# A change to a kernel

A Trainium2 kernel in raw Bass. Each change is traced through the code before it is run; then its result is given, and at the end why.

## The inputs

The reference program's inputs, by name, type and shape:

~~~text
x: float32 [16, 128, 512]
ctx_1024: float32 [16, 128, 256]
fside_BxSx2_0: float32 [16, 128, 2]
L0_xattn_Wq: float32 [512, 512]
L0_xattn_Wkv: float32 [256, 1024]
L0_xattn_Wout: float32 [512, 512]
L0_xattn_bout: float32 [512]
L0_ffn_gate_w: float32 [16, 512]
L0_ffn_bias: float32 [16]
L0_ffn_shared_w1: float32 [352, 512]
L0_ffn_shared_w3: float32 [352, 512]
L0_ffn_shared_w2: float32 [512, 352]
L0_ffn_w1: float32 [16, 352, 512]
L0_ffn_w3: float32 [16, 352, 512]
L0_ffn_w2: float32 [16, 512, 352]
~~~

## The kernel

This version passes the check below. Parts that the changes do not touch are left out, as marked.

~~~python
from contextlib import ExitStack
from math import pi
import concourse.bass as bass
from concourse import mybir
F32 = mybir.dt.float32
F16 = mybir.dt.float16
U32 = mybir.dt.uint32
I32 = mybir.dt.int32
ACT = mybir.ActivationFunctionType
ALU = mybir.AluOpType
AX_X = mybir.AxisListType.X
P = 128
B = 16
DIM, CTX_DIM = 512, 256
KC, KCC = DIM // P, CTX_DIM // P
HEADS, HD = 32, 16
PAIRS = HEADS // 2
STACK = 4 * HD
CH = 4
NCH = HEADS // CH
HALF = HEADS // 2
RING = 4
PLACED = 8
SUB = 2
COUNTED, TABLED = 5, 11
ROT = HD // 2
E, TOPK = 16, 2
INNER = 352
W13 = 2 * INNER
ICH = [(0, P), (P, P), (2 * P, INNER - 2 * P)]
T = B * P
GROUPS = B * TOPK
LEAST = (T * TOPK) // (SUB * P)
TILES = LEAST + E - 1
SUBS = SUB * TILES
SHARED = B // SUB
# ... lines 37 to 55 left out
def build(nc, x, ctxT, pos, wq, wkv, wo, bout, gateT, gbias, s13, s2, e13, e2, out):
    with ExitStack() as stack:
        def sb(name, shape, dt=F32):
            return stack.enter_context(nc.sbuf_tensor(name, shape, dt))
        def ps(name, shape, dt=F32):
            return stack.enter_context(nc.psum_tensor(name, shape, dt))
        def sem(name):
            return stack.enter_context(nc.semaphore(name))
        xn2_dram = nc.dram_tensor("xn2_dram", [T, 2 * DIM], F16, kind="Internal").ap()
        xn2T_dram = nc.dram_tensor("xn2T_dram", [T, 2 * DIM], F16, kind="Internal").ap()
        stream = sb("stream", [P, B, DIM])
# ... lines 67 to 69 left out
        parts = used_twice[:, 8 * DIM:12 * DIM].bitcast(F16).rearrange("p (h k) -> p h k", k=STACK)
# ... lines 71 to 77 left out
        ident16 = sb("ident16", [P, P], F16)
        before = sb("before", [P, P], F16)
        ones16 = sb("ones16", [P, P], F16)
# ... lines 81 to 86 left out
        ctx_sb = sb("ctx_sb", [P, 2, KCC, P])
# ... lines 88 to 92 left out
        rot = sb("rot", [P, 2 * DIM])
        swp = sb("swp", [P, 2 * DIM])
        used_twice_too = sb("used_twice_too", [P, 10 * DIM])
        kT = used_twice_too[:, 4 * DIM:6 * DIM].bitcast(F16).rearrange("p (m t) -> p m t", t=P)
        qT = used_twice_too[:, 8 * DIM:10 * DIM].bitcast(F16).rearrange("p (m t) -> p m t", t=P)
# ... lines 98 to 100 left out
        negmax = sb("negmax", [P, 2, STACK], F16)
        negmaxT = sb("negmaxT", [P, P], F16)
# ... lines 103 to 150 left out
        w13 = sb("w13", [P, 2, KC, W13])
        w2 = sb("w2", [P, 2, len(ICH), DIM])
# ... lines 153 to 159 left out
        def split_in(words):
            at = words.bitcast(F16)
            return (at[:, 0:2 * KC * W13].rearrange("p (a c n) -> p a c n", a=2, c=KC),
                    at[:, 2 * KC * W13:].rearrange("p (a c n) -> p a c n", a=2, c=len(ICH)))
        split = {0: split_in(used_twice_too[:, 0:each]), 1: split_in(used_twice[:, each:2 * each]),
                 "shared": split_in(used_twice[:, 0:each])}
        xe = sb("xe", [P, 2, 2, DIM], F16)
        xeT = sb("xeT", [P, 2, 2, KC, P], F16)
        act_g = sb("act_g", [P, INNER])
        hidden = sb("hidden", [P, len(ICH) * P])
        hiddenT = sb("hiddenT", [P, 2, len(ICH), P], F16)
        xn2_parts = sb("xn2_parts", [P, 2, 2, DIM], F16)
# ... lines 172 to 184 stand in the diff
        p_table = p_v[:, 0:2 * SUBS]
        w_o = sem("w_o"); w_hi = sem("w_hi"); w_lo = sem("w_lo"); ctx_hi = sem("ctx_hi"); ctx_lo = sem("ctx_lo"); w_q = sem("w_q"); w_kv = sem("w_kv"); w_late = sem("w_late"); w_shared = sem("w_shared")
        x_early = sem("x_early"); x_late = sem("x_late"); pos_loaded = sem("pos_loaded")
        ctx_loaded = sem("ctx_loaded")
        cleared = sem("cleared"); ident_ready = sem("ident_ready"); consts = sem("consts"); zeroed = sem("zeroed")
        trig = sem("trig"); sines = sem("sines"); rot_setup = sem("rot_setup"); tables_ready = sem("tables_ready"); w_bout = sem("w_bout");
        ln1_step = sem("ln1_step"); rstd1_ready = sem("rstd1_ready")
        xnT_done = sem("xnT_done"); xnT_hi = sem("xnT_hi"); xnT_lo = sem("xnT_lo")
        q_done = sem("q_done"); k_done = sem("k_done"); v_done = sem("v_done"); v_ready = sem("v_ready")
# ... lines 194 to 203 stand in the diff
        shifted = sem("shifted"); exp_ready = sem("exp_ready")
        pv_done = sem("pv_done"); summed_v_kept = sem("summed_v_kept"); recip_ready = sem("recip_ready")
        spread_done = sem("spread_done"); attn_ready = sem("attn_ready")
# ... lines 207 to 210 left out
        xn2_stored = sem("xn2_stored"); xn2T_stored = sem("xn2T_stored"); gate_done = sem("gate_done"); logits_kept = sem("logits_kept")
# ... lines 212 to 218 left out
        hi13 = sem("hi13"); lo13 = sem("lo13")
        hi2 = sem("hi2"); lo2 = sem("lo2")
        sems = TileSems(sem)
        out_stored = sem("out_stored"); y_added = sem("y_added")
        x_t = x.rearrange("b p d -> p b d")
        block = stack.enter_context(nc.Block())
# ... lines 225 to 234 stand in the diff
            def step(b, par):
                def on(d, part, *args):
                    if isinstance(b, int) and b + d == 0 and part in ahead:
                        return
                    if not isinstance(b, int) or 0 <= b + d < B:
                        part(b + d, (par + d) % 2, *args)
                body(b, on)
            for b in range(first, loop_from):
                step(b, b % 2)
            with eng.Fori(0, loops) as r:
                for u in range(2):
                    step(r * 2 + (loop_from + u), (loop_from + u) % 2)
            for b in range(loop_from + 2 * loops, last + 1):
                step(b, b % 2)
# ... lines 249 to 251 left out
        def pairs(body, eng, ahead=None, halves=False):
            kinds = ["shared"] * SHARED + ["routed"] * TILES + [None] * 2
            parts = [(u,) for u in range(SUB)] if halves else [()]
# ... lines 255 to 288 left out
        def _(sp):
            sp.nop().then_inc(xn2_stored, 16)
            sp.dma_start(stream[:, 0:1, :], x_t[:, 0:1, :]).then_inc(x_early, 16)
            sp.dma_start(wkv_in, wkv.rearrange("(c p) n -> p c n", p=P)).then_inc(w_kv, 16)
            sp.dma_start(ctx_sb[:, 0], ctxT[0].rearrange("(c p) t -> p c t", p=P)).then_inc(ctx_loaded, 16)
            sp.dma_start(wq_in, wq.rearrange("(c p) n -> p c n", p=P)).then_inc(w_q, 16)
            sp.wait_ge(ctx_loaded, 16)
            sp.wait_ge(x_early, 16)
# ... lines 297 to 306 stand in the diff
                sp.wait_ge(xn2_lo, b + 1)
                sp.wait_ge(xn2_stored, b * 16 + 16)
                sp.dma_start(xn2_dram[bass.ds(b * P, P)], xn2_parts[:, par].rearrange("p a d -> p (a d)")).then_inc(xn2_stored, 16)
            def store_xn2T(b, par):
# ... lines 311 to 313 left out
                sp.dma_start(xn2T_dram[bass.ds(b * P, P)], xn2T[:].rearrange("p a c t -> p (a c t)")).then_inc(xn2T_stored, 16)
            def load_ctx(b, half):
                if later(b, 2):
# ... lines 317 to 336 stand in the diff
                new = {"cond": sp.value_load(tile_new[0:1, bass.ds(j - SHARED, 1)], min_val=0, max_val=1)} if kept else {}
                return e, new
            def load_weights(j, par, kept):
                e, new = expert_of(j, kept)
                done = split_no(j - 2) if kept else 1
                sp.wait_ge(lo13, done * KC)
                sp.dma_start(w13[:, par], e13[bass.ds(e, 1)].rearrange("o (c p) n -> p (o c) n", p=P), **new).then_inc(w13_loaded[par], 16)
                sp.wait_ge(lo2, done * len(ICH))
                sp.dma_start(w2[:, par, 0:2, :], e2[bass.ds(e, 1), 0:2 * P].rearrange("o (c p) n -> p (o c) n", p=P), **new).then_inc(w2_loaded[par], 16)
                sp.dma_start(w2[0:ICH[2][1], par, 2, :], e2[bass.ds(e, 1), 2 * P:INNER].rearrange("o p n -> (o p) n"), **new).then_inc(w2_loaded[par], 16)
            FIRST = SHARED // 2
            def ahead(j, par, kinds):
# ... lines 349 to 363 left out
        def _(pe):
            def xn_transpose(b, par):
# ... lines 366 to 370 left out
                for c in range(KC):
                    mm = pe.transpose(p_tr[:, c, :], xn[:, c * P:(c + 1) * P], ident[:])
                mm.then_inc(xnT_done, 1)
            PARTS = [(0, 0), (0, 1), (1, 0)]
            def product(to, rows, w, c, last):
                for r_part, w_part in PARTS:
                    mm = pe.matmul(to, rows[:, r_part, c, :], w[:, w_part, c, :],
                                   start=(c == 0 and r_part + w_part == 0), stop=(c == last and r_part == 1))
                return mm
            def project_q(b, par, c):
# ... lines 381 to 385 left out
                mm = product(p_qk[:], xnT, wq16, c, KC - 1)
                if c == KC - 1:
                    mm.then_inc(q_done, 1)
            def project_k(b, par, c):
# ... lines 390 to 395 left out
                mm = product(p_qk[:], ctx16[:, par], wkv16[:, :, :, 0:DIM], c, KCC - 1)
                if c == KCC - 1:
                    mm.then_inc(k_done, 1)
            def project_v(b, par, c):
                if c == 0:
                    pe.wait_ge(ctx_lo, b + 1)
                    if later(b, 1):
                        pe.wait_ge(v_ready, b)
                    if later(b, 3):
                        pe.wait_ge(ln2_step, b * 5 - 14)
# ... lines 406 to 432 stand in the diff
                        mm = pe.matmul(p_scored(2 * cc + a)[:, n * P:(n + 1) * P], qT[rows, CH * cc + n, :], kT[rows, CH * cc + n, :], start=True, stop=True)
# ... lines 434 to 446 stand in the diff
                        pe.matmul(p_scored(2 * cc + a)[:, n * P:(n + 1) * P], kT[rows, CH * cc + n, :], qT[rows, CH * cc + n, :], start=True, stop=False)
                    for a in range(2):
                        rows, at = slice(a * STACK, (a + 1) * STACK), a * STACK + CH * cc + n
                        mm = pe.matmul(p_scored(2 * cc + a)[:, n * P:(n + 1) * P], ident16[rows, at:at + 1].broadcast_to([STACK, P]), negmaxT[rows, :], start=False, stop=True)
                mm.then_inc(shifted, 1)
            def weigh_values(b, par, i):
# ... lines 453 to 462 left out
                for c in (2 * i, 2 * i + 1):
# ... lines 464 to 466 left out
                    for n in range(CH):
                        mm = pe.matmul(pv_sum[2 * HD * n:2 * HD * (n + 1), :], sum_row[:, c % 4, :], prob[:, c % RING, n * P:(n + 1) * P],
                                       start=False, stop=(c % 4 == 3), skip_group_check=True)
                mm.then_inc(pv_done, 1)
            def spread_recip(b, par, half):
                pe.wait_ge(recip_ready, b * 2 + half + 1)
                for n in range(2):
                    mm = pe.matmul(p_pv[:, n * P:(n + 1) * P], spread_to[:, n, :], recip[:], start=True, stop=True)
                mm.then_inc(spread_done, 1)
            def project_out(b, par, c):
                if c == 0:
                    pe.wait_ge(attnT_lo, b + 1)
                    if not later(b, 1):
                        pe.wait_ge(w_lo, KCC + 2 * KC)
                    last_v = B if isinstance(b, int) and b + 3 > B else b + 3
                    pe.wait_ge(v_ready, last_v)
                    if isinstance(b, int) and b + 3 > B:
                        pe.wait_ge(ln2_step, b * 5 - 4)
                mm = product(p_v[:], attnT, wo16, c, KC - 1)
                if c == KC - 1:
# ... lines 487 to 494 stand in the diff
                    for c in range(KC):
                        mm = pe.transpose(p_xT[:, a, c, :], xn2_parts[:, par, a, c * P:(c + 1) * P], ident16[:])
                mm.then_inc(xn2T_done, 1)
            def gate_logits(b, par):
                pe.wait_ge(xn2T_ready, b + 1)
                if not later(b, 1):
                    pe.wait_ge(gate_parts, 2)
                for c in range(KC):
                    mm = product(p_tr[:, 0, 0:E], xn2T, gate16, c, KC - 1)
                mm.then_inc(gate_done, 1)
# ... lines 505 to 545 stand in the diff
                    for c in range(KC):
                        mm = pe.transpose(p_xT[:, a, c, :], xe[:, u, a, c * P:(c + 1) * P], ident16[:])
                mm.then_inc(sems.xeT_done, 1)
            def rows_by(w, p_out, at, u):
                for c in range(KC):
                    for x_part, w_part in PARTS:
                        mm = pe.matmul(p_out, xeT[:, u, x_part, c, :], w[:, w_part, c, at:at + INNER],
                                       start=(c == 0 and x_part + w_part == 0), stop=(c == KC - 1 and x_part == 1))
                return mm
            def gate(n, u, j, par, kind):
                if kind == "shared":
                    pe.wait_ge(sems.xT_loaded[u], j * 16 + 16)
                else:
                    pe.wait_ge(sems.xeT_ready, n - (B - 1))
                    pe.wait_ge(lo13, split_no(j) * KC)
                rows_by(split["shared" if kind == "shared" else par][0], p_g, 0, u).then_inc(sems.g_done, 1)
            def up(n, u, j, par, kind):
                rows_by(split["shared" if kind == "shared" else par][0], p_u, INNER, u).then_inc(sems.u_done, 1)
            def hidden_transpose(n):
                pe.wait_ge(sems.hidden_ready, n + 1)
                for c in range(len(ICH)):
                    mm = pe.transpose(p_hT[:, c * P:(c + 1) * P], hidden[:, c * P:(c + 1) * P], ident[:])
                mm.then_inc(sems.hT_done, 1)
            def down(n, u, j, par, kind):
# ... lines 570 to 576 left out
                for c, (i, k) in enumerate(ICH):
                    for h_part, w_part in PARTS:
                        mm = pe.matmul(p_y[u][:], hiddenT[0:k, h_part, c, :], w[0:k, w_part, c, :],
                                       start=(c == 0 and h_part + w_part == 0), stop=(c == len(ICH) - 1 and h_part == 1))
                mm.then_inc(sems.y_done, 1)
            def count():
# ... lines 583 to 589 left out
                for g in range(GROUPS):
                    mm = pe.matmul(p_total, ones16[:], mask16[:, g, :], start=(g == 0), stop=(g == GROUPS - 1))
                mm.then_inc(counted, 1)
            def place():
                pe.wait_ge(placed, GROUPS // PLACED + 1)
                for g in range(GROUPS):
                    pe.matmul(p_table, row_is[:, g, :], number_at[:, g].rearrange("p k t -> p (k t)"), start=(g == 0), stop=False)
                    mm = pe.matmul(p_table[:, SUBS:2 * SUBS], row_is[:, g, :], gate_lo_at[:, g, :], start=False, stop=(g == GROUPS - 1))
                mm.then_inc(table_made, 1)
            def pair(j, par, kinds):
                for u in range(SUB):
                    n = j * SUB + u
                    following = (n + 1, 1, j, par, kinds[0]) if u == 0 else (n + 1, 0, j + 1, 1 - par, kinds[1])
# ... lines 603 to 610 stand in the diff
                    down(n, u, j, par, kinds[0])
                    if kinds[0] == "shared" and n == 0:
                        xn2_transpose(B - 1, 1)
                    if kinds[0] == "shared":
                        if n == COUNTED:
# ... lines 616 to 632 stand in the diff
        def _(act):
            def xnT_copy(b, par):
                act.wait_ge(xnT_done, b + 1)
                if later(b, 1):
                    act.wait_ge(q_done, b)
                act.copy(xnT[:, 0], p_tr[:]).then_inc(xnT_hi, 1)
            def v_copy(b, par):
                act.wait_ge(v_done, b + 1)
                if later(b, 2):
                    act.wait_ge(pv_done, b * 4 - 4)
                act.activation(v_part[:, par], p_v[:].rearrange("p (m a d) -> p m a d", a=2, d=HD), ACT.Copy, scale=1 / W_SCALE).then_inc(v_ready, 1)
# ... lines 644 to 668 stand in the diff
                    act.wait_ge(pv_done, b * 4 + (c // 2 - 1))
                act.activation(prob[:, c % RING, :], p_scored(c)[:], ACT.Exp, scale=SCALE).then_inc(exp_ready, 1)
            def summed_v_copy(b, par, half):
                act.wait_ge(pv_done, b * 4 + (2 * half + 2))
                if later(b, 1):
                    act.wait_ge(attn_ready, b * 2 - 1 + half)
                act.copy(summed_v[:, half], p_pv[:, 0:3 * P]).then_inc(summed_v_kept, 1)
# ... lines 676 to 680 left out
            def xn2T_copy(b, par):
                act.wait_ge(xn2T_done, b + 1)
                if later(b, 1):
                    act.wait_ge(gate_done, b)
                    act.wait_ge(xn2T_stored, b * 16)
                act.copy(xn2T[:], p_xT).then_inc(xn2T_ready, 1)
            def xn2_high(b, par):
# ... lines 688 to 693 left out
            def ctx_high(b, par):
# ... lines 695 to 699 left out
            def weights_high(to, rows, chunks, loaded):
                act.wait_ge(loaded, 16)
                for c in range(chunks):
                    act.activation(to[:, 0, c], rows[:, c], ACT.Copy, scale=W_SCALE).then_inc(w_hi, 1)
            def split_shared13():
                act.wait_ge(w_shared, 3 * 16)
                act.wait_ge(q_done, B)
                act.wait_ge(k_done, B)
                act.wait_ge(v_done, B)
# ... lines 709 to 716 stand in the diff
                act.wait_ge(gate_done, b + 1)
                act.activation(logits[:, bass.ds(b, 1), :], p_tr[:, 0:1, 0:E], ACT.Copy, scale=1 / W_SCALE).then_inc(logits_kept, 1)
# ... lines 719 to 724 stand in the diff
            act.activation(cos_t[:].rearrange("p b (r two) -> p b r two", two=2)[:, :, :, 0], turns[:], ACT.Sin).then_inc(sines, 1)
# ... lines 726 to 757 stand in the diff
                    act.activation(gate16[:, 0], gate_sb[:], ACT.Copy, scale=W_SCALE).then_inc(gate_parts, 1)
                if isinstance(b, int) and b == B + 1:
                    split_shared13()
            def xeT_copy(n, u):
                act.wait_ge(sems.xeT_done, n - (B - 1))
                act.wait_ge(sems.u_done, n - 1)
                act.copy(xeT[:, u], p_xT).then_inc(sems.xeT_ready, 1)
            def gate_act(n):
                act.wait_ge(sems.g_done, n + 1)
                if later(n, 1):
# ... lines 768 to 774 stand in the diff
                    act.wait_ge(sems.y_done, n)
                act.copy(hiddenT[:, 0], p_hT.rearrange("p (c t) -> p c t", t=P)).then_inc(sems.hT_hi, 1)
            def w13_high(j, par, c):
                if c == 0:
                    if isinstance(j, int) and j == SHARED:
# ... lines 780 to 782 left out
                act.activation(split[par][0][:, 0, c], w13[:, par, c], ACT.Copy, scale=W_SCALE).then_inc(hi13, 1)
# ... lines 784 to 793 left out
            def scores_of_experts():
                act.wait_ge(logits_kept, B)
                act.activation(score[:], logits[:], ACT.Exp, scale=-1.0).then_inc(gate_exp, 1)
            def pair(j, par, kinds):
                n = j * SUB
                split_next = kinds[1] == "routed"
                hT_high(n)
                if split_next:
                    w13_high(j + 1, 1 - par, 0)
# ... lines 803 to 809 stand in the diff
                    w13_high(j + 1, 1 - par, 3)
                if kinds[1] == "shared":
                    load_rows(n + 2, 0)
                elif kinds[1]:
                    xeT_copy(n + 2, 0)
                if kinds[0] == "shared" and n == 0:
                    xn2T_copy(B - 1, 1)
# ... lines 817 to 833 left out
        def _(dve):
# ... lines 835 to 854 left out
            def ln1_norm(b, par):
# ... lines 856 to 866 left out
            def xnT_low(b, par):
# ... lines 868 to 877 left out
            def turn(rows, at, b, done, turned, kept):
                dve.wait_ge(done, b + 1)
                if later(b, 1):
                    dve.wait_ge(kept, b)
                cos_b = cos_t[:, bass.ds(b, 1), :].broadcast_to([P, HEADS, HD])
                dve.tensor_tensor(rot[:, at:at + DIM].rearrange("p (h d) -> p h d", d=HD), rows.rearrange("p (h d) -> p h d", d=HD), cos_b, ALU.mult).then_inc(turned, 1)
                r4 = rows.rearrange("p (h r two) -> p h r two", two=2, r=ROT)
                s4 = swp[:, at:at + DIM].rearrange("p (h r two) -> p h r two", two=2, r=ROT)
                t4 = sin_t[:, bass.ds(b, 1), :].rearrange("p o (r two) -> p o r two", two=2)
# ... lines 887 to 906 stand in the diff
                    dve.wait_ge(negT_done, b)
                at = CH * (c // 2)
                dve.tensor_reduce(negmax[:, c % 2, at:at + CH], p_scored(c)[:].rearrange("p (h t) -> p h t", t=P),
                                  AX_X, ALU.max, negate=True).then_inc(max_ready, 1)
            def neg_copy(b, par):
# ... lines 912 to 918 stand in the diff
                    dve.wait_ge(spread_done, b * 2 + half)
                dve.reciprocal(recip[:], summed_v[:, half, 2 * P:3 * P]).then_inc(recip_ready, 1)
            def normalise(b, par, half):
                dve.wait_ge(spread_done, b * 2 + half + 1)
                if later(b, 1):
                    dve.wait_ge(attnT_lo, b)
                dve.tensor_tensor(attn[:, half], p_pv[:, 0:2 * P], summed_v[:, half, 0:2 * P], ALU.mult).then_inc(attn_ready, 1)
            def w2_low(to, par, c):
# ... lines 927 to 932 left out
            def split_shared13(chunks):
                dve.wait_ge(w_shared, 3 * 16)
                for c in chunks:
                    dve.wait_ge(hi13, c + 1)
                    w13_low(split["shared"], 0, c)
# ... lines 938 to 948 left out
            half = ROT // 2
# ... lines 950 to 970 left out
            dve.tensor_scalar(cos_p[:, :, :, 1], cos_p[:, :, :, 0], 1 / W_SCALE, None, ALU.mult)
            dve.tensor_scalar(sin_p[:, :, :, 0], sin_p[:, :, :, 1], -1 / W_SCALE, None, ALU.mult).then_inc(tables_ready, 1)
            dve.wait_ge(tables_ready, 1)
            dve.tensor_scalar(cos_p[:, :, :, 0], cos_p[:, :, :, 0], 1 / W_SCALE, None, ALU.mult)
            dve.tensor_scalar(sin_p[:, :, :, 1], sin_p[:, :, :, 1], 1 / W_SCALE, None, ALU.mult).then_inc(tables_ready, 1)
            dve.wait_ge(tables_ready, 2)
            weights_low(wq16, wq_in, KC, KCC)
# ... lines 978 to 1017 stand in the diff
                dve.wait_ge(sems.u_done, n + 1)
                if later(n, 1):
                    dve.wait_ge(sems.hT_done, n)
                dve.tensor_tensor(hidden[:, 0:INNER], p_u, act_g[:], ALU.mult).then_inc(sems.hidden_ready, 1)
            def hT_low(n):
                dve.wait_ge(sems.hT_hi, n + 1)
                dve.tensor_tensor(hiddenT[:, 1], p_hT.rearrange("p (c t) -> p c t", t=P), hiddenT[:, 0], ALU.subtract).then_inc(sems.hT_lo, 1)
# ... lines 1025 to 1075 left out
            def tiles_make():
                dve.wait_ge(counted, 1)
                rows = SUB * P
# ... lines 1079 to 1106 left out
            def gates_of(part):
                to, of = ((number_at[:, :, 1, :], gate_hi), (gate_lo_at, gate_lo))[part]
# ... lines 1109 to 1160 left out
        def _(pool):
# ... lines 1162 to 1164 left out
            def rstd1_make(b, par):
                rstd(ln1_step, b * 4 + 3, rstd1, mv1, rstd1_ready)
            def rstd2_make(b, par):
                rstd(ln2_step, b * 5 + 4, rstd2, mv2, rstd2_ready)
            def ctx_low(b, par):
# ... lines 1170 to 1198 left out
            for n in range(2):
                pool.affine_select(out=spread_to[:, n].rearrange("p (j a d) -> p j a d", a=2, d=HD),
                                   in_=spread_to[:, n].rearrange("p (j a d) -> p j a d", a=2, d=HD), compare_op=ALU.not_equal, fill=1.0,
                                   base=-2 * n, pattern=[[-2 * HD, 4], [-1, 2], [0, HD]], channel_multiplier=1).then_inc(cleared, 1)
            pool.wait_ge(cleared, 22)
            pool.nop().then_inc(consts, 1)
            def row(b):
                return stream[:, bass.ds(b, 1), :].rearrange("p o d -> p (o d)")
            def bias_add(b, par):
                if not later(b, 1):
                    pool.wait_ge(w_bout, 16)
                pool.wait_ge(ln1_step, b * 4 + 4)
# ... lines 1211 to 1232 stand in the diff
            def xn2_low(b, par):
# ... lines 1234 to 1250 stand in the diff
                pool.wait_ge(from_copied, q + 1)
                if later(j, SHARED + 1):
                    pool.wait_ge(sems.xeT_done, (j - SHARED) * SUB + (u - 1))
                pool.tensor_tensor(carrier_pool[:, u:u + 1], minus_half[:], minus_half[:], ALU.mult)
                pool.indirect_dma_start(out=xe[:, u].rearrange("p a d -> p (a d)"), out_offset=None, in_=xn2_dram,
                                        in_offset=bass.IndirectOffsetOnAxis(ap=from_at[:, par, u:u + 1], axis=0)).then_inc(sems.xe_gathered[u], 16)
            def ahead(j, par, kinds, u):
                if kinds[0] == "routed" and kinds[2]:
# ... lines 1259 to 1310 left out
~~~

## The check

Each version is built for the chip and then run in the instruction-level simulator with its race detector on. The run must end, and the outputs must be finite and agree with the reference within bounds. A version can fail by a data race, a semaphore race, a deadlock, NaN or inf, wrong values, a read of memory that it has not written, or a refusal by the build. The simulator fills memory that was never written with NaN and refuses most reads of bytes that still belong to an earlier tile.

## Change 1, to the kernel above

~~~diff
--- before.py
+++ after.py
@@ -172,13 +172,12 @@
         p_tr = ps("p_tr", [P, KC, P])
         p_qk = ps("p_qk", [P, DIM])
         p_v = ps("p_v", [P, DIM])
-        p_st32 = ps("p_st", [P, 512])
-        p_st = p_st32[:].bitcast(F16).rearrange("p (n t) -> p n t", t=P)
-        p_sc = [ps(f"p_sc{n}", [P, CH * P]) for n in range(3)]
+        p_sc = [ps(f"p_sc{n}", [P, CH * P]) for n in range(4)]
         p_pv = ps("p_pv", [P, 512])
         pv_sum = p_pv[:, 2 * P:3 * P]
         p_xT = p_tr[:].rearrange("p c t -> p (c t)").bitcast(F16).rearrange("p (a c t) -> p a c t", a=2, t=P)
-        p_g, p_u, p_hT = p_qk[:, 0:INNER], p_st32[:, 0:INNER], p_pv[:, 0:len(ICH) * P]
+        p_neg = p_xT[:, 0, 0, :]
+        p_g, p_u, p_hT = p_qk[:, 0:INNER], p_sc[3][:, 0:INNER], p_pv[:, 0:len(ICH) * P]
         p_y = p_sc
         p_rank = p_sc[2][:].rearrange("p (g e) -> p g e", e=E)
         p_total = p_v[:, 0:E]
@@ -194,10 +193,9 @@
         turned_q, turned_k = sem("turned_q"), sem("turned_k")
         q_rot, k_rot = sem("q_rot"), sem("k_rot")
         q_hi, k_hi = sem("q_hi"), sem("k_hi")
-        q_lo, k_lo = sem("q_lo"), sem("k_lo")
         q_parts, k_parts = sem("q_parts"), sem("k_parts")
         bias_added = sem("bias_added")
-        stacked = [sem(f"stacked{g}") for g in range(4)]
+        turning = sem("turning")
         qT_ready = [sem(f"qT_ready{g}") for g in range(2)]; kT_ready = [sem(f"kT_ready{g}") for g in range(2)]
         scored = sem("scored"); max_ready = sem("max_ready")
         negT_done = sem("negT_done"); negT_ready = sem("negT_ready")
@@ -225,10 +223,16 @@
         v_part = vpad.rearrange("p b (m a) d -> p b m (a d)", a=2)
         v_part = bass.AP(v_part.tensor, v_part.offset, [v_part.ap[0], [HEADS * 2 * HD, 2], [4 * HD, PAIRS], [3 * HD, 2], [1, HD]])
         attn_rows = attn[:].rearrange("p a n -> p (a n)").rearrange("p (c t) -> p c t", t=P)
+        q_part = parts[:, 0:HEADS].rearrange("p h (t u d) -> p h t u d", t=2, u=2)
+        k_part = parts[:, HEADS:2 * HEADS]
+        k_hi_part = bass.AP(k_part.tensor, k_part.offset, [k_part.ap[0], k_part.ap[1], [3 * HD, 2], [1, HD]])
+        k_lo_part = k_part[:, :, HD:3 * HD].rearrange("p h (t d) -> p h t d", t=2)
+        def twice_each(rows):
+            return rows.rearrange("p (h o d) -> p h o d", o=1, d=HD).broadcast_to([P, HEADS, 2, HD])
         def head(c, n):
             return 2 * CH * (c // 2) + 2 * n + c % 2
         def p_scored(c):
-            return p_sc[1 + c // 2 % 2 if c % 2 else 0]
+            return p_sc[c // 2 % 2 * 2 + c % 2]
         def later(b, n):
             return not isinstance(b, int) or b >= n
         def pipeline(body, eng, first, last, loop_from, loops, ahead=()):
@@ -297,10 +301,6 @@
             sp.dma_start(ctx_sb[:, 1], ctxT[1].rearrange("(c p) t -> p c t", p=P)).then_inc(ctx_loaded, 16)
             sp.dma_start(stream[:, 1:2, :], x_t[:, 1:2, :]).then_inc(x_early, 16)
             sp.dma_start(wo_in, wo.rearrange("(c p) n -> p c n", p=P)).then_inc(w_o, 16)
-            sp.wait_ge(ctx_lo, 1)
-            sp.wait_ge(ctx_loaded, 2 * 16)
-            sp.dma_start(ctx_sb[:, 0], ctxT[2].rearrange("(c p) t -> p c t", p=P)).then_inc(ctx_loaded, 16)
-            sp.dma_start(stream[:, 2:B, :], x_t[:, 2:B, :]).then_inc(x_late, 16)
             sp.dma_start(gate_sb[:], gateT.rearrange("(c p) n -> p c n", p=P)).then_inc(w_late, 16)
             sp.dma_start(gbias_sb[:], gbias.partition_broadcast(P)).then_inc(w_late, 16)
             def store_xn2(b, par):
@@ -317,20 +317,30 @@
                     sp.wait_ge(ctx_lo, b - 1)
                 sp.wait_ge(ctx_loaded, b * 16)
                 sp.dma_start(ctx_sb[:, half], ctxT[bass.ds(b, 1)].rearrange("o (c p) t -> p (o c) t", p=P)).then_inc(ctx_loaded, 16)
+            def turn_parts(b, par, to, ready, parts_ready, at, half):
+                sp.wait_ge(parts_ready, b + 1)
+                if later(b, 1):
+                    sp.wait_ge(shifted, b * (NCH // 2) - (2 - 2 * half))
+                sp.nop().then_inc(turning, 1)
+                heads = slice(at + HALF * half, at + HALF * (half + 1))
+                sp.dma_start_transpose(to[:, 8 * half:8 * half + 8, :], parts[:, heads, :].rearrange("p h k -> p (h k)")).then_inc(ready[half], 16)
+            def turn_q_parts(b, par, half):
+                turn_parts(b, par, qT, qT_ready, q_parts, 0, half)
+            def turn_k_parts(b, par, half):
+                turn_parts(b, par, kT, kT_ready, k_parts, HEADS, half)
             def step(b, on):
-                on(4, load_ctx)
-                on(-1, store_xn2)
-                on(-1, store_xn2T)
-                if isinstance(b, int) and b == B - 4:
+                on(-2, turn_k_parts, 0)
+                on(-2, turn_q_parts, 0)
+                on(-5, store_xn2)
+                on(1, load_ctx)
+                on(-2, turn_k_parts, 1)
+                on(-5, store_xn2T)
+                on(-2, turn_q_parts, 1)
+                if isinstance(b, int) and b == B - 1:
                     sp.wait_ge(xn2T_stored, 2 * 16)
                     for n in range(2):
                         sp.dma_start(xeT[:, n].rearrange("p a c t -> p (a c t)"), xn2T_dram[n * P:(n + 1) * P]).then_inc(sems.xT_loaded[n], 16)
-            load_ctx(3, 1)
-            sp.wait_ge(w_lo, KCC + 2 * KC)
-            sp.dma_start(w13[:, 0], s13.rearrange("(c p) n -> p c n", p=P)).then_inc(w_shared, 16)
-            sp.dma_start(w2[:, 0, 0:2, :], s2[0:2 * P].rearrange("(c p) n -> p c n", p=P)).then_inc(w_shared, 16)
-            sp.dma_start(w2[0:ICH[2][1], 0, 2, :], s2[2 * P:INNER]).then_inc(w_shared, 16)
-            pipeline(step, sp, 0, B, 2, (B - 6) // 2)
+            pipeline(step, sp, 1, B + 4, 5, (B - 6) // 2)
             sp.wait_ge(xn2_stored, B * 16 + 16)
             def expert_of(j, kept):
                 e = sp.value_load(tile_expert_i[0:1, bass.ds(j - SHARED, 1)], min_val=0, max_val=E - 1)
@@ -406,27 +416,14 @@
                 mm = product(p_v[:], ctx16[:, par], wkv16[:, :, :, DIM:2 * DIM], c, KCC - 1)
                 if c == KCC - 1:
                     mm.then_inc(v_done, 1)
-            def stack_transpose(b, par, g):
-                if g % 2:
-                    pe.wait_ge(k_parts, b * 2 + 2)
-                else:
-                    pe.wait_ge(q_parts, b + 1)
-                if g == 1 and later(b, 1):
-                    pe.wait_ge(negT_ready, b)
-                elif g != 1:
-                    pe.wait_ge({0: kT_ready[0], 2: qT_ready[0], 3: qT_ready[1]}[g], b + 1)
-                for n in range(8):
-                    h = g % 2 * HEADS + 2 * (8 * (g // 2) + n)
-                    mm = pe.transpose(p_st[:, n, :], parts[:, h:h + 2, :].rearrange("p h k -> p (h k)"), ident16[:])
-                mm.then_inc(stacked[g], 1)
             def scores(b, par, cc):
                 if cc % 2 == 0:
-                    pe.wait_ge(qT_ready[cc // 2], b + 1)
-                    pe.wait_ge(kT_ready[cc // 2], b + 1)
-                if cc:
-                    pe.wait_ge(max_ready, b * NCH + (2 * cc - 1))
+                    pe.wait_ge(qT_ready[cc // 2], b * 16 + 16)
+                    pe.wait_ge(kT_ready[cc // 2], b * 16 + 16)
+                if cc >= 2:
+                    pe.wait_ge(max_ready, b * NCH + (2 * cc - 2))
                 elif later(b, 1):
-                    pe.wait_ge(exp_ready, b * NCH - 1)
+                    pe.wait_ge(exp_ready, b * NCH + (2 * cc - 2))
                 for n in range(CH):
                     for a in range(2):
                         rows = slice(a * STACK, (a + 1) * STACK)
@@ -434,13 +431,16 @@
                 mm.then_inc(scored, 1)
             def negmax_transpose(b, par):
                 pe.wait_ge(max_ready, b * NCH + NCH)
-                pe.wait_ge(kT_ready[1], b + 1)
-                pe.transpose(p_st[:, 0, :], negmax[:].rearrange("p a h -> p (a h)"), ident16[:]).then_inc(negT_done, 1)
+                last_xn = B if isinstance(b, int) and b + 3 > B else b + 3
+                pe.wait_ge(xnT_lo, last_xn)
+                if isinstance(b, int) and b + 3 > B:
+                    pe.wait_ge(logits_kept, b - 1)
+                pe.transpose(p_neg, negmax[:].rearrange("p a h -> p (a h)"), ident16[:]).then_inc(negT_done, 1)
             def shifted_scores(b, par, cc):
                 if cc == 0:
                     pe.wait_ge(negT_ready, b + 1)
-                else:
-                    pe.wait_ge(exp_ready, b * NCH + (2 * cc - 1))
+                elif cc >= 2:
+                    pe.wait_ge(exp_ready, b * NCH + (2 * cc - 2))
                 for n in range(CH):
                     for a in range(2):
                         rows = slice(a * STACK, (a + 1) * STACK)
@@ -487,8 +487,8 @@
                     mm.then_inc(wo_done, 1)
             def xn2_transpose(b, par):
                 pe.wait_ge(xn2_lo, b + 1)
-                last_xn = B if isinstance(b, int) and b + 4 > B else b + 4
-                pe.wait_ge(xnT_lo, last_xn)
+                last_neg = B if isinstance(b, int) and b + 2 > B else b + 2
+                pe.wait_ge(negT_ready, last_neg)
                 if later(b, 1):
                     pe.wait_ge(logits_kept, b)
                 for a in range(2):
@@ -505,41 +505,43 @@
             pe.wait_ge(ident_ready, 1)
             xn_transpose(0, 0)
             def step(b, on):
-                on(-3, spread_recip, 1)
+                on(-4, project_out, 0)
+                on(-4, project_out, 1)
+                on(-1, project_k, 1)
+                on(-3, negmax_transpose)
+                on(-4, project_out, 2)
+                on(-3, shifted_scores, 0)
+                on(-3, shifted_scores, 1)
+                on(-4, project_out, 3)
+                on(-3, weigh_values, 0)
+                on(-3, weigh_values, 1)
+                on(-3, shifted_scores, 2)
+                on(-3, shifted_scores, 3)
                 on(-1, project_q, 0)
-                on(-2, scores, 2)
-                on(-4, xn2_transpose)
+                on(-3, spread_recip, 0)
                 on(-1, project_q, 1)
-                on(-2, scores, 3)
+                on(-2, scores, 0)
+                on(-2, scores, 1)
+                on(-3, weigh_values, 2)
+                on(-3, weigh_values, 3)
                 on(-1, project_q, 2)
                 on(-1, project_q, 3)
-                on(-3, project_out, 0)
-                on(-2, negmax_transpose)
-                on(-3, project_out, 1)
-                on(-2, shifted_scores, 0)
-                on(-3, project_out, 2)
-                on(-3, project_out, 3)
-                on(-2, shifted_scores, 1)
-                on(-2, weigh_values, 0)
-                on(-1, stack_transpose, 1)
-                on(-2, shifted_scores, 2)
-                on(-2, weigh_values, 1)
+                if isinstance(b, int) and b == B + 2:
+                    pe.wait_ge(turned_q, B * 3)
+                    pe.wait_ge(lo13, KC)
+                    gate(0, 0, 0, 0, "shared")
+                on(-4, xn2_transpose)
+                on(-1, project_v, 0)
+                on(-3, spread_recip, 1)
+                on(-2, scores, 2)
+                on(-2, scores, 3)
+                if isinstance(b, int) and b == B + 2:
+                    pe.wait_ge(exp_ready, B * NCH)
+                    up(0, 0, 0, 0, "shared")
+                on(-4, gate_logits)
+                on(-1, project_v, 1)
+                on(0, xn_transpose)
                 on(0, project_k, 0)
-                on(0, project_k, 1)
-                on(-4, gate_logits)
-                on(-1, stack_transpose, 0)
-                on(-2, shifted_scores, 3)
-                on(-2, spread_recip, 0)
-                on(0, xn_transpose)
-                on(-1, stack_transpose, 2)
-                on(-1, scores, 0)
-                on(-2, weigh_values, 2)
-                on(-2, weigh_values, 3)
-                on(0, project_v, 0)
-                on(-1, stack_transpose, 3)
-                on(-1, scores, 1)
-                on(0, project_v, 1)
-            pipeline(step, pe, 0, B + 1, 6, (B - 6) // 2, ahead=[xn_transpose])
             def rows_transpose(n, u, j):
                 pe.wait_ge(sems.xe_gathered[u], (j - (SHARED - 1)) * 16)
                 for a in range(2):
@@ -603,8 +605,8 @@
                     hidden_transpose(n)
                     if following[-1]:
                         gate(*following)
-                        if kinds[0] == "shared" and n < 2:
-                            gate_logits(B - 2 + n, n)
+                        if kinds[0] == "shared" and n == 1:
+                            gate_logits(B - 1, 1)
                         up(*following)
                     if kinds[1] == "routed":
                         rows_transpose(n + 2, u, j + 1)
@@ -616,17 +618,10 @@
                             count()
                         if n == TABLED:
                             place()
-            pe.wait_ge(turned_q, B * 3)
-            pe.wait_ge(lo13, KC)
-            gate(0, 0, 0, 0, "shared")
-            spread_recip(B - 1, 1, 1)
-            pe.wait_ge(negT_ready, B)
-            up(0, 0, 0, 0, "shared")
-            xn2_transpose(B - 2, 0)
+            pipeline(step, pe, 0, B + 2, 6, (B - 6) // 2, ahead=[xn_transpose])
             for c in range(KC):
                 project_out(B - 1, 1, c)
             pe.wait_ge(attn_ready, B * 2)
-            pe.wait_ge(exp_ready, B * NCH)
             pe.wait_ge(lo2, len(ICH))
             pairs(pair, pe)
         @block.scalar
@@ -644,25 +639,15 @@
             def q_high(b, par):
                 act.wait_ge(q_rot, b + 1)
                 if later(b, 1):
-                    act.wait_ge(stacked[0], b)
-                    act.wait_ge(stacked[2], b)
-                act.copy(parts[:, 0:HEADS, 0:HD], rot[:, 0:DIM].rearrange("p (h d) -> p h d", d=HD)).then_inc(q_hi, 1)
+                    act.wait_ge(qT_ready[0], b * 16)
+                    act.wait_ge(qT_ready[1], b * 16)
+                act.copy(q_part[:, :, :, 0, :], twice_each(rot[:, 0:DIM])).then_inc(q_hi, 1)
             def k_high(b, par):
                 act.wait_ge(k_rot, b + 1)
                 if later(b, 1):
-                    act.wait_ge(stacked[1], b)
-                    act.wait_ge(stacked[3], b)
-                act.copy(parts[:, HEADS:2 * HEADS, 0:HD], rot[:, DIM:2 * DIM].rearrange("p (h d) -> p h d", d=HD)).then_inc(k_hi, 1)
-            def qT_copy(b, par, half):
-                act.wait_ge(stacked[2 * half], b + 1)
-                if later(b, 1):
-                    act.wait_ge(shifted, b * (NCH // 2) - (2 - 2 * half))
-                act.copy(qT[:, 8 * half:8 * half + 8, :], p_st[:]).then_inc(qT_ready[half], 1)
-            def kT_copy(b, par):
-                act.wait_ge(stacked[3], b + 1)
-                if later(b, 1):
-                    act.wait_ge(shifted, b * (NCH // 2))
-                act.copy(kT[:, 8:16, :], p_st[:]).then_inc(kT_ready[1], 1)
+                    act.wait_ge(kT_ready[0], b * 16)
+                    act.wait_ge(kT_ready[1], b * 16)
+                act.copy(k_hi_part, twice_each(rot[:, DIM:2 * DIM])).then_inc(k_hi, 1)
             def exp(b, par, c):
                 act.wait_ge(shifted, b * (NCH // 2) + (c // 2 + 1))
                 if later(b, 1) or c >= RING:
@@ -709,8 +694,7 @@
                 for c in range(KC):
                     act.activation(split["shared"][0][:, 0, c], w13[:, 0, c], ACT.Copy, scale=W_SCALE).then_inc(hi13, 1)
             def split_shared2():
-                for g in range(4):
-                    act.wait_ge(stacked[g], B)
+                act.wait_ge(qT_ready[0], B * 16)
                 for c, (i, k) in enumerate(ICH):
                     act.activation(split["shared"][1][0:k, 0, c], w2[0:k, 0, c], ACT.Copy, scale=W_SCALE).then_inc(hi2, 1)
             def keep_logits(b, par):
@@ -719,6 +703,7 @@
             act.dma_start(pos_sb[:], pos).then_inc(pos_loaded, 16)
             weights_high(wkv16, wkv_in, KCC, w_kv)
             ctx_high(0, 0)
+            act.dma_start(stream[:, 2:B, :], x_t[:, 2:B, :]).then_inc(x_late, 16)
             xnT_copy(0, 0)
             act.wait_ge(trig, 4)
             act.activation(sin_t[:].rearrange("p b (r two) -> p b r two", two=2)[:, :, :, 1], angle[:], ACT.Sin).then_inc(sines, 1)
@@ -726,32 +711,34 @@
             weights_high(wq16, wq_in, KC, w_q)
             act.wait_ge(zeroed, 1)
             def step(b, on):
-                on(-5, xn2T_copy)
-                on(0, ctx_high)
-                on(-2, v_copy)
+                on(-1, xnT_copy)
+                on(-2, q_high)
                 on(-3, exp, 0)
                 on(-3, exp, 1)
-                on(-2, q_high)
                 on(-3, exp, 2)
                 on(-3, exp, 3)
+                on(-3, summed_v_copy, 0)
                 on(-3, exp, 4)
-                on(-3, summed_v_copy, 0)
-                on(-5, keep_logits)
                 on(-3, exp, 5)
-                on(-2, qT_copy, 0)
                 on(-3, exp, 6)
                 on(-3, exp, 7)
                 if isinstance(b, int) and b == B + 2:
                     split_shared2()
-                on(-1, xnT_copy)
-                on(-2, qT_copy, 1)
+                on(-4, xn2_high)
                 on(-3, summed_v_copy, 1)
-                on(-4, xn2_high)
                 if isinstance(b, int) and b == B + 2:
                     gate_act(0)
+                on(0, ctx_high)
                 on(-1, k_high)
-                on(-2, kT_copy)
+                on(-4, xn2T_copy)
                 on(-3, attnT_high)
+                on(-4, keep_logits)
+                on(-1, v_copy)
+                if isinstance(b, int) and b == 4:
+                    act.wait_ge(w_lo, KCC + 2 * KC)
+                    act.dma_start(w13[:, 0], s13.rearrange("(c p) n -> p c n", p=P)).then_inc(w_shared, 16)
+                    act.dma_start(w2[:, 0, 0:2, :], s2[0:2 * P].rearrange("(c p) n -> p c n", p=P)).then_inc(w_shared, 16)
+                    act.dma_start(w2[0:ICH[2][1], 0, 2, :], s2[2 * P:INNER]).then_inc(w_shared, 16)
                 if isinstance(b, int) and b == 2:
                     weights_high(wo16, wo_in, KC, w_o)
                     act.wait_ge(w_late, 2 * 16)
@@ -768,7 +755,6 @@
                     act.wait_ge(sems.hidden_ready, n)
                 act.activation(act_g[:], p_g, ACT.Silu, scale=1 / W_SCALE).then_inc(sems.act_ready, 1)
             pipeline(step, act, 0, B + 2, 6, (B - 6) // 2, ahead=[ctx_high, xnT_copy])
-            xn2T_copy(B - 2, 0)
             def hT_high(n):
                 act.wait_ge(sems.hT_done, n + 1)
                 if later(n, 1):
@@ -803,7 +789,6 @@
                     w13_high(j + 1, 1 - par, 1)
                 gate_act(n + 1)
                 if kinds[0] == "shared" and n == 0:
-                    keep_logits(B - 2, 0)
                     xn2_high(B - 1, 1)
                 if split_next:
                     w13_high(j + 1, 1 - par, 2)
@@ -887,20 +872,15 @@
                 for side in range(2):
                     dve.tensor_tensor(s4[:, :, :, side], r4[:, :, :, 1 - side], t4[:, :, :, side].broadcast_to([P, HEADS, ROT]), ALU.mult).then_inc(turned, 1)
             def q_turn(b, par):
-                turn(p_qk[:], 0, b, q_done, turned_q, q_lo)
+                turn(p_qk[:], 0, b, q_done, turned_q, q_parts)
             def k_turn(b, par):
-                turn(p_qk[:], DIM, b, k_done, turned_k, k_lo)
+                turn(p_qk[:], DIM, b, k_done, turned_k, k_parts)
             def q_sum(b, par):
                 dve.wait_ge(turned_q, b * 3 + 3)
                 dve.tensor_tensor(rot[:, 0:DIM], rot[:, 0:DIM], swp[:, 0:DIM], ALU.add).then_inc(q_rot, 1)
             def k_sum(b, par):
                 dve.wait_ge(turned_k, b * 3 + 3)
                 dve.tensor_tensor(rot[:, DIM:2 * DIM], rot[:, DIM:2 * DIM], swp[:, DIM:2 * DIM], ALU.add).then_inc(k_rot, 1)
-            def kT_copy(b, par):
-                dve.wait_ge(stacked[1], b + 1)
-                if later(b, 1):
-                    dve.wait_ge(shifted, b * (NCH // 2) - 2)
-                dve.tensor_copy(kT[:, 0:8, :], p_st[:]).then_inc(kT_ready[0], 1)
             def row_max(b, par, c):
                 dve.wait_ge(scored, b * (NCH // 2) + (c // 2 + 1))
                 if c == 0 and later(b, 1):
@@ -912,7 +892,7 @@
                 dve.wait_ge(negT_done, b + 1)
                 if later(b, 1):
                     dve.wait_ge(shifted, b * (NCH // 2))
-                dve.tensor_copy(negmaxT[:], p_st[:, 0, :]).then_inc(negT_ready, 1)
+                dve.tensor_copy(negmaxT[:], p_neg).then_inc(negT_ready, 1)
             def sums_invert(b, par, half):
                 dve.wait_ge(summed_v_kept, b * 2 + half + 1)
                 if half or later(b, 1):
@@ -978,40 +958,39 @@
             k_turn(0, 0)
             k_sum(0, 0)
             def step(b, on):
-                on(-2, q_turn)
+                on(-3, row_max, 4)
+                on(-3, row_max, 5)
+                on(-3, row_max, 6)
+                on(-3, row_max, 7)
                 on(-2, q_sum)
+                on(-1, xnT_low)
+                on(-3, neg_copy)
+                if isinstance(b, int) and b == B + 2:
+                    split_shared13((0, 1))
                 on(0, ln1_stats)
+                on(-1, k_turn)
                 on(-4, residual)
-                on(-2, kT_copy)
                 on(-4, ln2_stats)
                 if isinstance(b, int) and b == B + 2:
                     split_shared13((2, 3))
+                on(0, ln1_norm)
                 on(-3, sums_invert, 0)
-                on(-1, k_turn)
+                on(-1, k_sum)
                 on(-3, normalise, 0)
                 on(-4, ln2_norm)
                 if isinstance(b, int) and b == B + 2:
                     split_shared2()
-                on(-1, k_sum)
                 on(-2, row_max, 0)
                 on(-2, row_max, 1)
-                on(-1, xnT_low)
+                on(-2, row_max, 2)
+                on(-2, row_max, 3)
                 on(-3, sums_invert, 1)
-                on(-2, row_max, 2)
+                on(-1, q_turn)
                 on(-3, normalise, 1)
-                on(-2, row_max, 3)
-                on(-2, row_max, 4)
-                on(-2, row_max, 5)
-                on(-2, row_max, 6)
-                on(-2, row_max, 7)
-                on(0, ln1_norm)
-                on(-2, neg_copy)
                 if isinstance(b, int) and b == 2:
                     weights_low(wo16, wo_in, KC, KCC + KC)
                     dve.wait_ge(gate_parts, 1)
                     dve.scalar_tensor_tensor(gate16[:, 1], gate_sb[:], W_SCALE, gate16[:, 0], ALU.mult, ALU.subtract).then_inc(gate_parts, 1)
-                if isinstance(b, int) and b == B + 1:
-                    split_shared13((0, 1))
             pipeline(step, dve, 0, B + 2, 6, (B - 6) // 2, ahead=[ln1_stats, ln1_norm, xnT_low, k_turn, k_sum])
             def hidden_make(n):
                 dve.wait_ge(sems.act_ready, n + 1)
@@ -1211,22 +1190,10 @@
                 pool.tensor_tensor(row(b), row(b), bout_sb[:], ALU.add).then_inc(bias_added, 1)
             def q_low(b, par):
                 pool.wait_ge(q_hi, b + 1)
-                pool.tensor_tensor(parts[:, 0:HEADS, HD:2 * HD], rot[:, 0:DIM].rearrange("p (h d) -> p h d", d=HD), parts[:, 0:HEADS, 0:HD],
-                                   ALU.subtract).then_inc(q_lo, 1)
+                pool.tensor_tensor(q_part[:, :, :, 1, :], twice_each(rot[:, 0:DIM]), q_part[:, :, :, 0, :], ALU.subtract).then_inc(q_parts, 1)
             def k_low(b, par):
                 pool.wait_ge(k_hi, b + 1)
-                pool.tensor_tensor(parts[:, HEADS:2 * HEADS, HD:2 * HD], rot[:, DIM:2 * DIM].rearrange("p (h d) -> p h d", d=HD), parts[:, HEADS:2 * HEADS, 0:HD],
-                                   ALU.subtract).then_inc(k_lo, 1)
-            def q_double(b, par):
-                pool.wait_ge(q_lo, b + 1)
-                q = parts[:, 0:HEADS]
-                pool.tensor_tensor(q[:, :, 2 * HD:4 * HD], q[:, :, 0:2 * HD], ones16[:, 0:2 * HD].rearrange("p (o d) -> p o d", o=1).broadcast_to([P, HEADS, 2 * HD]), ALU.mult).then_inc(q_parts, 1)
-            def k_double(b, par):
-                pool.wait_ge(k_lo, b + 1)
-                k = parts[:, HEADS:2 * HEADS]
-                one_of_each = ones16[:, 0:HD].rearrange("p (o d) -> p o d", o=1).broadcast_to([P, HEADS, HD])
-                pool.tensor_tensor(k[:, :, 2 * HD:3 * HD], k[:, :, HD:2 * HD], one_of_each, ALU.mult).then_inc(k_parts, 1)
-                pool.tensor_tensor(k[:, :, 3 * HD:4 * HD], k[:, :, 0:HD], one_of_each, ALU.mult).then_inc(k_parts, 1)
+                pool.tensor_tensor(k_lo_part, twice_each(rot[:, DIM:2 * DIM]), k_hi_part, ALU.subtract).then_inc(k_parts, 1)
             def attnT_low(b, par):
                 pool.wait_ge(attnT_hi, b + 1)
                 pool.tensor_tensor(attnT[:, 1], attn_rows, attnT[:, 0], ALU.subtract).then_inc(attnT_lo, 1)
@@ -1234,17 +1201,15 @@
                 pool.wait_ge(xn2_hi, b + 1)
                 pool.tensor_tensor(xn2_parts[:, par, 1], xn2[:, par], xn2_parts[:, par, 0], ALU.subtract).then_inc(xn2_lo, 1)
             def step(b, on):
-                on(-1, rstd1_make)
-                on(-5, xn2_low)
-                on(-2, k_low)
                 on(-4, attnT_low)
-                on(-2, k_double)
                 on(-2, q_low)
-                on(-2, q_double)
+                on(0, rstd1_make)
+                on(-4, rstd2_make)
+                on(-4, xn2_low)
                 on(-2, bias_add)
                 on(0, ctx_low)
-                on(-4, rstd2_make)
-            pipeline(step, pool, 0, B + 4, 6, (B - 6) // 2, ahead=[rstd1_make, ctx_low])
+                on(-1, k_low)
+            pipeline(step, pool, 0, B + 3, 6, (B - 6) // 2, ahead=[rstd1_make, ctx_low])
             def gather(j, par, u):
                 q = (j - SHARED) * SUB + u
                 pool.tensor_copy(from_at[:, par, u:u + 1], from_rows[:, bass.ds(q, 1)]).then_inc(from_copied, 1)
~~~

### Trace

1. Hunks in order.
- PSUM: `p_st` goes, `p_sc` grows from 3 to 4 tensors, `p_neg` is a view in `p_tr`, and `p_u` moves to `p_sc[3]`.
- Semaphores: `q_lo`, `k_lo`, `stacked` go; `turning` is added.
- Views: `q_part`, `k_hi_part`, `k_lo_part`, `twice_each`; new `p_scored` rotation.
- SP: `x_late` and `w_shared` loads leave; four `dma_start_transpose` per batch arrive; pipeline bounds become 1..B+4.
- PE: `stack_transpose` goes; new waits in `scores`, `negmax_transpose`, `shifted_scores`, `xn2_transpose`; new step order.
- ACT: doubled writes in `q_high`/`k_high`; copies removed; `split_shared2` waits on `qT_ready[0]`; the `x_late` and `w_shared` loads arrive.
- DVE: `kT_copy` goes, `kept` becomes `q_parts`/`k_parts`, new order.
- Pool: the doubles go; `q_low`/`k_low` write both copies; pipeline ends at B+3.

2. PSUM space. `p_tr`, `p_qk`, `p_v`, four `p_sc` and `p_pv` are eight tensors of 2 KiB, which is all eight banks. No `ps(` call is hidden in a place that both versions show otherwise, and the old total was also eight.

3. Do the parts keep their layout? Old q per head: hi, lo, hi, lo. `q_part[:, :, :, 0, :]` is hi at 0 and 2*HD, index 1 is lo at HD and 3*HD. Old k: hi, lo, lo, hi. `k_hi_part` steps `[3 * HD, 2]`, giving 0 and 48; `k_lo_part` is 16..48. All 64 columns are written, with three free dims each. `bass.AP(k_part.tensor, ...)` on a bitcast view relies on the handle keeping F16; `v_part` uses the same construction on an AP named `vpad`, whose definition is left out.

4. Is the DMA transpose legal? The Trainium skill's DMA page wants HWDGE, a 2-byte dtype, partitions in multiples of 16 and an SBUF destination. SP, F16, 128 and `qT`/`kT` meet that. Input is [128, 16*64=1024], output [128, 8, 128]; block n holds heads 2n and 2n+1, as the removed loop did. The blocked output form is the builder's convention and is not shown. ACT issues only plain loads, so there is one transposing stream.

5. Transpose ordering. `turn_parts` waits `shifted` at `b * 4 - 2` for half 0: cc 0 and 1 of batch b-1, the readers of `qT[0:8]`. Half 1 waits 4b. `q_high` waits both `qT_ready` at b*16, so `parts` is not rewritten under a read. Each semaphore has one DMA in flight: the next turn needs `shifted` from scores that waited for the full 16. Readers wait `b * 16 + 16`.

6. Score banks. c = 0..7 map to 0,1,2,3,0,1,2,3. `scores` cc=2 waits `max_ready` 8b+2 (c 0,1 read); cc=3 waits 8b+4. For cc=0, `exp_ready` 8b-2 means exps 4 and 5 of b-1 are done, the last of banks 0,1. cc=1 waits 8b. `shifted_scores` cc=1 has no wait, but cc=0 already waited for `negT_ready`, after all eight maxima. cc=2 and 3 wait for 8b+2 and 8b+4.

7. `p_tr` sharing. PE step s uses it in the order negmax(s-3), xn2(s-4), logits(s-4), xn(s). negmax waits `xnT_lo` s. At b=13 this is 16; at b=14 it adds `logits_kept` 13, at b=15 14, matching logits 12 and 13. `xn2_transpose` waits `negT_ready` s-2, covering neg(s-3). For s=3 no xn2 runs, but `shifted_scores` waits `negT_ready` 1 before xn(3). The waits in `xn_transpose` against `logits_kept` are left out; its place after `gate_logits` at -4 is kept.

8. `p_v`. project_out(s-4) waits `v_ready` s-1; project_v(s-1) waits `ln2_step` 5(s-1)-14 = 5(s-4)+1, the residual of s-4. At b=14 the wait is 5*14-4=66=13*5+1. The distance of three between the two parts is unchanged. `v_copy(s-1)` waits `pv_done` 4(s-2), so batch s-3, same parity, is finished.

9. Can step s cycle? ACT starts with xnT_copy(s-1), then q_high(s-2), fed by q_sum(s-2) after row_max 4-7 of s-3, whose scores ended in PE step s-1. xnT_low then lets negmax, neg_copy, shifted and exp run. Pool q_low(s-2) feeds SP turn_q(s-2,0), which needs only shifted 0,1 of s-3. turn_k(s-2,1) needs shifted 2,3, which need exps 0-3. `load_ctx(s+1)` waits `ctx_lo` s, made in Pool step s-1. k_high(s-1) waits `kT_ready` of s-2, issued in SP step s without needing k_high. xn2T_copy(s-4) waits the store of s-5, which SP reaches after turn_k half 1. No cycle closes.

10. First trips. k(0) chunk 0 is in PE step 0, chunk 1 in step 1 with no dependence on DVE steps; DVE's early `k_turn(0, 0)` then proceeds. SP step 1 only does load_ctx(2, 0), waiting `ctx_lo` 1 and `ctx_loaded` 32. Step 2 turns batch 0. The SP loop runs b=5..14, so load_ctx reaches 15 and stores start at 0. ACT's shared load in step 4 waits `w_lo` 10, completed by DVE step 2.

11. Last trips. Pool step 19 gives attnT_low, rstd2 and xn2_low of 15; SP step 20 stores 15. At step 18 PE's `gate` waits `lo13` 4: DVE makes it before sums_invert(15,0), from `hi13` of ACT step 17. ACT `gate_act(0)` follows xn2_high(14), which needs ln2_norm(14) and `rstd2`. `up` writes `p_sc[3]` after `exp_ready` 128. DVE `split_shared2` has `hi2` from earlier in ACT step 18.

12. Does waiting only `qT_ready[0]` in `split_shared2` leave a race? The shared split is (2*4*704 + 2*3*512)/2 = 4352 words. `parts` begins at word 4096. The overlap of 256 words is 512 F16, heads 0..7 of q, last read by turn_q half 0. The wait at 256 closes it. The split at 4352 upward is used for routed experts, after the attention.

13. `turn` now waits for `q_parts`/`k_parts`, each one increment per batch from Pool's last read of `rot`; ACT's read is before it through `q_hi`. `turning` is never waited on. xn2T_stored is at 160 or more by SP step 15, so the wait for 32 is met.

14. No fault was found. The riskiest access is the DMA read of `parts` beside its rewrites, closed by `act.wait_ge(qT_ready[1], b * 16)` and its partners. What remains open is the builder's acceptance of the transpose shape and the hidden waits. The forecast is that the version passes.

Verdict before the run: it passes the check (chance of passing: 76 in 100).

### Result

The version passed the check. It also gave the right result on a Trainium2 chip.

## Why change 1 passed

A near version failed with a data race:

~~~text
PsumBankConflict: PSUM bank conflict (core 0): PE WRITE(p_tr) and the earlier Activation READ(p_tr) both use PSUM bank 0, partitions 0-31, and nothing orders them: the earlier instruction is Activation instruction #305 and engine PE is only synchronized with Activation instructions through #304.
Prior Instruction I-5491 : ACT Activation wait:S[gate_done]>=14 out=[dt.float32@logits_set+208:[[256, 128], [1, 16]]] in=[dt.float32@p_tr_set:[[512, 128], [1, 16]], 0, 0.00390625, 0] func=ActivationFunctionType.Copy  update:S[logits_kept]++1
[cut]
~~~

From that version to this one:

~~~diff
--- before.py
+++ after.py
@@ -337,5 +337,5 @@
                 on(-5, store_xn2T)
                 on(-2, turn_q_parts, 1)
-                if isinstance(b, int) and b == B - 4:
+                if isinstance(b, int) and b == B - 1:
                     sp.wait_ge(xn2T_stored, 2 * 16)
                     for n in range(2):
@@ -434,4 +434,6 @@
                 last_xn = B if isinstance(b, int) and b + 3 > B else b + 3
                 pe.wait_ge(xnT_lo, last_xn)
+                if isinstance(b, int) and b + 3 > B:
+                    pe.wait_ge(logits_kept, b - 1)
                 pe.transpose(p_neg, negmax[:].rearrange("p a h -> p (a h)"), ident16[:]).then_inc(negT_done, 1)
             def shifted_scores(b, par, cc):
~~~

The easiest place to break is `p_tr`, which now also holds `p_neg`. In step 18 PE runs `negmax_transpose(15)`, and the last PE write there was `gate_logits(13)` in step 17; no `xn_transpose` stands between them. The line that keeps it right is `pe.wait_ge(logits_kept, b - 1)`: 14 at b=15, so the copy of batch 13's logits has finished.

The near version lacks it. Its message shows the ACT read with `gate_done` >= 14 at `logits` offset 208 = 13*16, which is batch 13, and PE ordered only through the instruction before. The PE write is likely `negmax_transpose(15)`. Earlier batches are safe: `project_out(s-4)` waits `v_ready` s-1, and ACT issues `v_copy(s-2)` after `keep_logits(s-5)` on a strict FIFO. At b=14 the added wait is thus redundant; for `project_out(14)` the count stays at 16 and covers nothing newer.

The deciding rule comes from the message and the Trainium skill's PSUM page: two engines on one bank and quadrant must be ordered.

The other line matters too. The SP loop covers b=5..14 symbolically, so `b == B - 4` is never true as an int; `xT_loaded` would never rise and `gate` would hang (not run). `b == B - 1` is the first static step after it.

The trace in hindsight. The forecast was right. Step 7 decided it, with `logits_kept` 13 and 14 against logits 12 and 13, recounted and correct. Step 7 left b up to 13 without a closing line for the kept logits; the `v_ready` wait closes it. Steps 10 and 13 hold the facts (loop to 14, load in step 15) but never say that the test fails inside the loop. Step 7's waits in `xn_transpose`, step 10's in `project_k`, step 11's in `xn2_high` and step 13's count of 160 rest on left-out lines. The result settles the blocked transpose shape and the view `k_hi_part`, on simulator and chip.

To carry over. When a new PE write joins a shared PSUM bank in a software pipeline, check the drain steps, where an intermediate stage no longer runs and a clamped wait stops covering the other engine's latest read. When loop bounds move, check that each `isinstance(b, int) and b == ...` test still falls outside the symbolic loop.
